# A change to a kernel

A Trainium2 kernel in raw Bass. Each change is traced through the code before it is run; then its result is given, and at the end why.

## The inputs

From the reference program:

~~~python
kernel_name = 'mk_conv_attn_hybrid_d2_conv_nhwc256_r4_ff904c'
~~~

The reference program's inputs, by name, type and shape:

~~~text
x: float32 [2, 16, 16, 64]
L0_conv_in_proj_w: float32 [64, 256]
L0_conv_conv_w: float32 [128, 128, 3, 3]
L0_conv_conv_b: float32 [128]
L0_conv_xproj_w: float32 [192, 128]
L0_conv_dt_w: float32 [4, 128, 16]
L0_conv_dt_b: float32 [4, 128]
L0_conv_A_logs: float32 [4, 128, 16]
L0_conv_Ds: float32 [4, 128]
L0_conv_out_proj_w: float32 [128, 64]
L1_attn_Wq: float32 [64, 64]
L1_attn_bq: float32 [64]
L1_attn_Wk: float32 [64, 64]
L1_attn_bk: float32 [64]
L1_attn_Wv: float32 [64, 64]
L1_attn_bv: float32 [64]
L1_ffn_router_w: float32 [8, 64]
L1_ffn_w1: float32 [8, 682, 64]
L1_ffn_w2: float32 [8, 64, 682]
L1_ffn_w3: float32 [8, 682, 64]
~~~

## The kernel

This version passes the check below. Parts that the changes do not touch are left out, as marked.

~~~python
import concourse.bass as bass
from concourse import mybir
from contextlib import ExitStack
FP32 = mybir.dt.float32
BF16 = mybir.dt.bfloat16
ALU = mybir.AluOpType
ACT = mybir.ActivationFunctionType
AX = mybir.AxisListType
B, H, W, C = 2, 16, 16, 64
L = H * W
T = B * L
P = 128
NT = T // P
D = 2 * C
N = 16
R = 16
K = 4
G = 32
E = 8
HID = 682
BODY = 4
LAG = 5
PAIRS = E // 2
STEPS = -(-2 * HID // P)
SHARED = HID // P
CUT = HID - SHARED * P
GROUPS = SHARED + 1
ORDER = [t for j in range(SHARED) for t in (j, SHARED + 1 + j)] + [SHARED]
TAPS = 9
WARM_UP = 6
FOLDS = 5
FOLD_PAIRS = 3
Z_AT = 3 * N + 6
GATED = 4 * BODY
FOLDED = PAIRS // 2
QK_AT = 3 * N
DELTA_AT = 7
TIMES_AT = [9, N + 2, 2 * N + 2]
PROJECT_AT = [8, N + 2, 2 * N + 2]
TURN_AT = [1, N - 1, N + 12, 2 * N + 12]
SCALED = [11, 13, 15,
# ... lines 42 to 45 left out
SCALE_LEAD = 2
ROWS_FROM = 4
EARLY_PAIRS = 2
DIRECT = 3
ROWS = 6
REACH = 3
WIN = P + 4
NEG = -1.0e30
def hybrid_kernel(nc, x_grp, x_chan, x_tok, in_proj, conv_w, conv_b, xproj, dt_wb, a_logs, d_skip,
                  out_proj, w_qkv, w_router, w_up, w_down, out):
    ctx = ExitStack()
    with ctx:
        def sb(name, shape, dt=FP32):
            return ctx.enter_context(nc.sbuf_tensor(name, shape, dt))
        def sem(name):
            return ctx.enter_context(nc.semaphore(name))
        ps = ctx.enter_context(nc.psum_tensor("ps", [P, 8, 512], FP32))
# ... lines 63 to 83 left out
        wdn = sb("wdn", [P, PAIRS, STEPS + 1, C])
        ident = sb("ident", [P, P])
# ... lines 86 to 104 left out
        delta = sb("delta", [D, K, T])
        du = sb("du", [D, 2, T])
# ... lines 107 to 109 left out
        gated = rings[:].rearrange("p r (q t) -> p (r q) t", q=BODY)
# ... lines 111 to 115 left out
        c_rows = nc.dram_tensor("c_rows", (K, N, T), FP32, kind="Internal").ap()
        yg = sb("yg", [D, T])
        t1 = sb("t1", [P, NT, C])
        t2 = sb("t2", [P, NT, C])
# ... lines 120 to 146 left out
        oh1 = sb("oh1", [P, NT, E])
        oh2 = sb("oh2", [P, NT, E])
        pb2 = sb("pb2", [P, NT, E])
        gate = sb("gate", [P, NT, E])
        si = sb("si", [P, 2, T])
        ysb = sb("ysb", [P, T])
        gy = sb("gy", [P, NT, 2, C])
        acc = sb("acc", [P, NT, 2, C])
        res = sb("res", [P, NT, C])
        stack = sb("stack", [P, C])
        gT = sb("gT", [E, T])
        g_rows = nc.dram_tensor("g_rows", (E, T), FP32, kind="Internal").ap()
        gb = sb("gb", [P, FOLDED, 2, T])
        gmap = sb("gmap", [P, FOLDED, T])
        fdg = sb("fdg", [P, FOLDED, 2, T])
        mixed = sb("mixed", [P, T])
        warm = sb("warm", [P, T], BF16)
        x_in, xc_in, xt_in, win_in, conv_in, prm_in, qkv_in, out_in = (
# ... lines 165 to 174 left out
        shared_zero = sem("shared_zero")
# ... lines 176 to 207 left out
                             "mx_ready", "pr_ready"))
        prT_ready, prT_kept_a, prT_kept_d, o_ready, fd_kept_d, fd_kept_a = (
            sem(n) for n in ("prT_ready", "prT_kept_a", "prT_kept_d", "o_ready", "fd_kept_d", "fd_kept_a"))
        fT_ready, lo_ready, lsub_ready, le_ready = (
            sem(n) for n in ("fT_ready", "lo_ready", "lsub_ready", "le_ready"))
        y_piece, y_turned, half_ready = (sem(n) for n in ("y_piece", "y_turned", "half_ready"))
        acc_set = sem("acc_set")
        stack_set, gate_ready, gT_ready, gT_kept, rows_stored, mixed_ready = (
            sem(n) for n in ("stack_set", "gate_ready", "gT_ready", "gT_kept", "rows_stored", "mixed_ready"))
        gate_in = [sem(f"gate_in{i}") for i in range(FOLDED)]
        map_in = [sem(f"map_in{i}") for i in range(FOLDED)]
        fdg_ready = sem("fdg_ready")
        up_ready, silu_ready, glu_ready, down_done, y_kept, yT_ready, y_added = (
            sem(n) for n in ("up_ready", "silu_ready", "glu_ready", "down_done", "y_kept", "yT_ready",
                             "y_added"))
        def tile_rows(s):
            return min(P, 2 * HID - ORDER[s] * P)
        def row_slot(n):
            return (n - ROWS_FROM) % ROWS
        def row_loads(n):
            return 16 * ((n - ROWS_FROM) // ROWS + 1)
        def groups_through(S):
            return GROUPS * (S // STEPS) + S % STEPS // 2 + 1
        def of_odd(ap, odd):
            return ap.rearrange("p (h o n) -> p h o n", h=K // 2, o=2)[:, :, odd, :]
        block = ctx.enter_context(nc.Block())
        def driven(q):
            return ps[:, BANKS_IN[q], :]
        def wait(eng, s, value):
            if isinstance(value, int) and value <= 0:
                return
            eng.wait_ge(s, value)
        def states_loop(body):
            for k in range(K):
                for i in range(N // BODY):
                    body(k, i)
        BANK_XP, BANK_C, BANK_Y = 2, 4, 6
        BANKS_DT = (7, 4, 5, 2)
        BANK_TURN = 4
        BANKS_IN = (0, 1, 3, 7)
        BANK_XPT, BANK_COMB = 3, 4
        BANK_WINT, BANKS_FOLD, BANK_FILL = 6, (0, 5), 2
        BANK_WARM = 4
        PRM_IN = 16 * 4
        BANK_H, BANK_O = 0, 6
        @block.sync
        def _(sp):
# ... lines 255 to 271 left out
            def load_up(pair):
                for which in range(2):
                    sp.dma_start(wup[which * C:(which + 1) * C, pair], w_up[:, pair, which]).then_inc(up_in[pair], 16)
            def load_down(pair):
                first, second, to = w_down[2 * pair], w_down[2 * pair + 1], wdn[:, pair]
                own = P - CUT
                full = (HID - own) // P
                last = HID - own - full * P
                for dst, src in (
                        (to[:, 0:SHARED, :], first[0:SHARED * P].rearrange("(j p) c -> p j c", p=P)),
                        (to[0:CUT, SHARED, :], first[SHARED * P:HID]),
                        (to[CUT:P, SHARED + 1, :], second[0:own]),
                        (to[:, SHARED + 2:SHARED + 2 + full, :],
                         second[own:own + full * P].rearrange("(j p) c -> p j c", p=P)),
                        (to[0:last, SHARED + 2 + full, :], second[own + full * P:HID])):
                    sp.dma_start(dst, src).then_inc(down_in[pair], 16)
            for pair in range(EARLY_PAIRS):
                load_up(pair)
            sp.wait_ge(shared_zero, 1)
            for pair in range(EARLY_PAIRS):
                load_down(pair)
            for k in range(K):
# ... lines 294 to 296 left out
                for n in range(max(k * N, ROWS_FROM), (k + 1) * N):
                    if n >= ROWS_FROM + ROWS:
                        sp.wait_ge(weighted, n - ROWS + 1)
                    sp.dma_start(cr[:, row_slot(n)], c_rows[k, n % N:n % N + 1].broadcast_to([P, T])).then_inc(row_in[row_slot(n)], 16)
                    if N < n <= 2 * N and n % 8 == 4:
                        load_up(EARLY_PAIRS + (n - N) // 8)
                    if 2 * N < n <= 3 * N and n % 8 == 4:
                        load_down(EARLY_PAIRS + (n - 2 * N) // 8)
            sp.wait_ge(gT_kept, 1)
            sp.dma_start(g_rows, gT[:]).then_inc(rows_stored, 16)
            sp.wait_ge(rows_stored, 16)
            for f in range(FOLDED):
                pair = PAIRS - FOLDED + f
                for e in range(2):
                    row = g_rows[2 * pair + e:2 * pair + e + 1]
                    sp.dma_start(gb[C:2 * C, f, e], row.broadcast_to([C, T])).then_inc(gate_in[f], 16)
                for e, part in ((0, slice(0, CUT)), (1, slice(CUT, P))):
                    row = g_rows[2 * pair + e:2 * pair + e + 1]
                    sp.dma_start(gmap[part, f], row.broadcast_to([part.stop - part.start, T])).then_inc(map_in[f], 16)
            for b in range(B):
                sp.wait_ge(half_ready, b + 1)
                sp.dma_start(out[:, 2 * b:2 * b + 2, :], res[:, 2 * b:2 * b + 2, :]).then_inc(stored, 16)
            sp.wait_ge(stored, 16 * B)
        @block.gpsimd
        def _(pool):
            done = [0]
            def step(ins):
                done[0] += 1
                ins.then_inc(pool_step, 1)
            def wait_steps():
                pool.wait_ge(pool_step, done[0])
# ... lines 328 to 365 left out
            def times_u(k):
                pool.wait_ge(delta_ready, k + 1)
                pool.wait_ge(turned_ready, 1)
                nc.gpsimd.tensor_tensor(du[:, k % 2, :], delta[:, k, :], u[:, k // 2, :], ALU.mult).then_inc(du_ready, 1)
            def body(k, i):
                for q in range(BODY):
                    n = k * N + BODY * i + q
                    if n == K * N - 1:
                        break
                    wait(pool, scanned, n + 1)
                    if n >= ROWS_FROM:
                        pool.wait_ge(row_in[row_slot(n)], row_loads(n))
                    elif q % 2 == 0:
                        pool.wait_ge(c_kept, q // 2 + 1)
                    wait(pool, summed, n - BODY + 1)
                    nc.gpsimd.tensor_tensor(hc[:, q], hs[:, q], cr[:, row_slot(n)] if n >= ROWS_FROM else cs[:, q], ALU.mult).then_inc(weighted, 1)
                    if n in TIMES_AT:
                        times_u(k + 1)
            def by_columns(ap, inner):
                return ap.rearrange(f"p (b {inner}) -> p b w h", b=B, h=H, w=W)
            pool.wait_ge(u_ready, 1)
# ... lines 387 to 396 left out
            for f in range(FOLDED):
                for e in range(2):
                    pool.wait_ge(gate_in[f], 32)
                    nc.gpsimd.tensor_tensor(fdg[C:2 * C, f, e], fd[C:2 * C], gb[C:2 * C, f, e], ALU.mult).then_inc(fdg_ready, 1)
        @block.scalar
        def _(act):
# ... lines 403 to 410 left out
            act.wait_ge(winT_ready, 1)
            nc.scalar.activation(w_inT[:], ps[:, BANK_WINT, 0:C], ACT.Copy).then_inc(winT_kept, 1)
            nc.scalar.preload_act_table_set("exp_and_others")
            act.wait_ge(fold_ready, 1)
            nc.scalar.activation(w_fold[:, 0:FOLD_PAIRS].rearrange("p j o -> p (j o)"), ps[:, BANKS_FOLD[0], 0:FOLD_PAIRS * D],
                                 ACT.Copy).then_inc(fold_kept, 1)
            act.wait_ge(xpT_ready, K // 2)
            nc.scalar.activation(w_xpT[:].rearrange("r h c -> r (h c)"), ps[0:2 * R, BANK_XPT, 0:K // 2 * D], ACT.Copy).then_inc(xpT_kept, 1)
            act.wait_ge(fold_ready, 2)
            nc.scalar.activation(w_fold[:, FOLD_PAIRS], ps[:, BANKS_FOLD[1], 0:D], ACT.Copy).then_inc(fold_kept, 1)
# ... lines 421 to 426 left out
            def keep_rows(k):
                act.wait_ge(proj_ready, k + 1)
                wait(act, rows_out, 16 * k)
                nc.scalar.activation(cb[:], ps[0:2 * N, BANK_XP, :], ACT.Copy).then_inc(rows_kept, 1)
            def keep_part(k, part):
                if part == 0:
                    keep_rows(k)
                else:
                    act.wait_ge(rest_ready, 2 * (k - 1) + part)
                nc.scalar.activation(bc[:, k % 2, :], ps[0:6 * N, BANK_XP, :], ACT.Copy).then_inc(part_kept, 1)
            def softplus(k):
                act.wait_ge(dt_ready, k + 1)
                nc.scalar.activation(delta[:, k, :], ps[:, BANKS_DT[k], :], ACT.Softplus, bias=b_dt[:, k:k + 1]).then_inc(delta_ready, 1)
            def scale_state(n):
                j, k = SCALED.index(n), n // N
                act.wait_ge(bt_kept, 1)
                act.wait_ge(dut_kept, k + 1)
                if j >= 2:
                    act.wait_ge(b_ready, SCALED[j - 2] + 1)
                for t in range(NT):
                    last = nc.scalar.activation(scaled[:, j % 2, t, :], du_tok[:, k % 2, t, :], ACT.Copy,
                                                scale=b_tok[:, t, k // 2, k % 2 * N + n % N:k % 2 * N + n % N + 1])
                last.then_inc(scaled_ready, 1)
# ... lines 450 to 453 left out
            def body(k, i):
# ... lines 455 to 457 left out
                for q in range(BODY):
                    n = k * N + BODY * i + q
                    wait(act, scanned, n - BODY + 1)
                    col = BODY * i + q
                    nc.scalar.activation(da[:, q, :, 1:L],
# ... lines 463 to 467 left out
                    if q % 2 and n < ROWS_FROM:
                        two = slice(q - 1, q + 1)
                        act.wait_ge(c_ready, q // 2 + 1)
                        nc.scalar.activation(cs[:, two], ps[:, BANK_C:BANK_C + 2, :], ACT.Copy).then_inc(c_kept, 1)
                    if n - 1 in TURN_AT:
                        j = TURN_AT.index(n - 1)
                        act.wait_ge(dut_ready, j + 1)
                        nc.scalar.activation(du_tok[:, j % 2].rearrange("p t d -> p (t d)"), ps[:, BANK_TURN if j else BANK_XP, :],
                                             ACT.Copy).then_inc(dut_kept, 1)
                    elif n == 4:
                        act.wait_ge(bt_ready, 2)
                        nc.scalar.activation(b_tok[:].rearrange("p t h n -> p (t h n)"), ps[:, BANK_XP, 0:NT * 4 * N],
                                             ACT.Copy).then_inc(bt_kept, 1)
                    for k_next, first in zip(range(1, K), PROJECT_AT):
                        if n - first in (1, 3, 5):
# ... lines 483 to 493 left out
                    if n == QK_AT + 1:
                        act.wait_ge(wqkT_ready, 2)
                        nc.scalar.activation(wqkT[:].rearrange("d j c -> d (j c)"), ps[0:C, BANK_XP, 0:2 * (C + 1)],
                                             ACT.Copy).then_inc(wqkT_kept, 1)
                    elif n == QK_AT + 3:
                        act.wait_ge(wqk_ready, 1)
# ... lines 500 to 510 left out
            act.wait_ge(tnT_ready, 2)
            nc.scalar.activation(tnT[0:C, L:T], ps[0:C, 3, 0:L], ACT.Copy).then_inc(tnT_kept_a, 1)
            act.wait_ge(qk_ready, 2)
            nc.scalar.activation(qk[:, L:T], ps[0:C + 1, 2, 0:L], ACT.Copy).then_inc(qk_kept_a, 1)
            for t in range(NT):
                act.wait_ge(mx_ready, t // 2 + 1)
# ... lines 517 to 519 left out
            act.wait_ge(prT_ready, NT)
            nc.scalar.activation(prT[:, NT - 1], ps[:, NT - 1, 0:2 * P], ACT.Copy).then_inc(prT_kept_a, 1)
            nc.scalar.preload_act_table_set("sqrt_and_others")
            act.wait_ge(var_ready, 2 * NT)
            nc.scalar.activation(sd[:], mv[:, :, 1], ACT.Sqrt, bias=eps[:]).then_inc(sdt_ready, 1)
            nc.scalar.preload_act_table_set("silu_and_others")
            act.wait_ge(fT_ready, 2)
            nc.scalar.activation(fd[:, L:T], ps[:, 7, 0:L], ACT.Copy).then_inc(fd_kept_a, 1)
            def keep_pair(pair):
                act.wait_ge(down_done, GROUPS * (pair + 1))
                wait(act, yT_ready, pair)
                nc.scalar.activation(ysb[:], ps[:, BANK_O + pair % 2, :], ACT.Copy).then_inc(y_kept, 1)
            for pair in range(PAIRS):
                for s in range(STEPS):
                    S = STEPS * pair + s
                    rows = tile_rows(s)
                    act.wait_ge(up_ready, S + 1)
                    wait(act, glu_ready, S - 1)
                    nc.scalar.activation(si[0:rows, S % 2, :], ps[0:rows, BANK_H + 2 * (S % 3), :],
                                         ACT.Silu).then_inc(silu_ready, 1)
                    if S == 7:
                        nc.scalar.preload_act_table_set("exp_and_others")
                        act.wait_ge(lsub_ready, 1)
                        nc.scalar.activation(le[:], lo[:], ACT.Exp).then_inc(le_ready, 1)
                        nc.scalar.preload_act_table_set("silu_and_others")
                    if 0 < pair <= PAIRS - FOLDED and s == 4:
                        keep_pair(pair - 1)
                    if S == 13:
                        act.wait_ge(gT_ready, 1)
                        nc.scalar.activation(gT[:], ps[0:E, 7, :], ACT.Copy).then_inc(gT_kept, 1)
            act.wait_ge(down_done, GROUPS * PAIRS)
            act.wait_ge(yT_ready, PAIRS - FOLDED)
            for b in range(B):
                one = slice(b * L, (b + 1) * L)
                nc.scalar.activation(ysb[:, one], ps[:, BANK_O, one], ACT.Copy).then_inc(y_piece, 1)
        @block.vector
        def _(dve):
            done = [0]
            def chain(ins):
                done[0] += 1
                ins.then_inc(dve_step, 1)
                dve.wait_ge(dve_step, done[0])
# ... lines 562 to 578 left out
            def rows_of_17(b):
                at = xc[:, b * L:b * L + 1]
                return bass.AP(tensor=at.tensor, offset=at.offset, ap=[[T + 1, 2 * C], [W, H], [1, W + 1]])
            for b in range(B):
                nc.vector.tensor_scalar(x_col[:, b, 1:H + 1, 0:W + 1], rows_of_17(b), mr_c[:, b, 0:1], mr_c[:, b, 1:2],
                                        ALU.subtract, ALU.mult).then_inc(col_set, 1)
            dve.wait_ge(col_set, B)
            nc.vector.memset(x_col[0:C, :, 1:H + 1, 0:1], 0.0).then_inc(xn_ready, 1)
            nc.vector.memset(x_col[C:2 * C, :, 1:H + 1, W:W + 1], 0.0).then_inc(xn_ready, 1)
            for b in range(B):
                for copy in range(2):
                    half, first = slice(copy * C, (copy + 1) * C), b * L + 1 - copy
                    last = nc.vector.tensor_scalar(x_row[half, b, 1 - copy:1 - copy + H, 1:W + 1],
                                                   xc[half, first:first + L].rearrange("p (h w) -> p h w", h=H),
                                                   mr_c[half, b, 0:1], mr_c[half, b, 1:2], ALU.subtract, ALU.mult)
                last.then_inc(xrow_ready, 1)
            nc.vector.memset(wdn[:, :, SHARED:SHARED + 2, :], 0.0).then_inc(shared_zero, 1)
            nc.vector.memset(da[:, :, :, 0:1], 0.0).then_inc(da_zero, 1)
            nc.vector.memset(tnT[C:C + 1, :], 1.0).then_inc(tnT_kept, 1)
            nc.vector.memset(v[:, :, C:C + 1], 1.0).then_inc(v_ones, 1)
            def keep_comb(half):
                at = 2 * half * D
                nc.vector.tensor_copy(w_comb[:, 2 * half], ps[:, BANK_COMB, at:at + D]).then_inc(comb_kept, 1)
                nc.vector.tensor_copy(w_comb[:, 2 * half + 1, ::-1], ps[:, BANK_COMB, at + D:at + 2 * D]).then_inc(comb_kept, 1)
# ... lines 603 to 606 left out
            for half in range(K // 2):
                chain(nc.vector.tensor_scalar(d_cross[:, half, :], ident[:], dsk[:, 2 * half:2 * half + 1], None, ALU.mult))
                nc.vector.scalar_tensor_tensor(d_cross[:, half, :], flip[:], dsk[:, 2 * half + 1:2 * half + 2],
                                               d_cross[:, half, :], ALU.mult, ALU.add).then_inc(diag_ready, 1)
            def step(ins):
                done[0] += 1
                ins.then_inc(dve_step, 1)
                return done[0]
            def body(k, i):
                if i == 0:
                    dve.wait_ge(du_ready, k + 1)
                def times_b(q):
                    n = k * N + BODY * i + q
                    if n in SCALED:
                        return
                    dve.wait_ge(b_ready, n + 1)
                    nc.vector.tensor_tensor(driven(q), driven(q), du[:, k % 2, :], ALU.mult).then_inc(b_used, 1)
                def scan(q):
                    n = k * N + BODY * i + q
                    dve.wait_ge(da_ready, n + 1)
                    if n in SCALED:
                        dve.wait_ge(b_ready, n + 1)
                    else:
                        dve.wait_ge(b_used, n + 1 - sum(m < n for m in SCALED))
                    wait(dve, weighted, n - BODY + 1)
                    nc.vector.tensor_tensor_scan(hs[:, q, :], da[:, q].rearrange("p b l -> p (b l)"),
                                                 driven(q), 0.0, ALU.mult, ALU.add).then_inc(scanned, 1)
                if k == 0 and i == 1:
                    dve.wait_ge(aexp_ready, 2)
                    nc.vector.tensor_scalar(of_odd(a_neg[:], 1), of_odd(a_exp[:], 1), -1.0, None, ALU.mult).then_inc(aneg_ready, 1)
                times_b(0)
                for q in range(1, BODY):
# ... lines 639 to 641 left out
            dve.wait_ge(aexp_ready, 1)
            nc.vector.tensor_scalar(of_odd(a_neg[:], 0), of_odd(a_exp[:], 0), -1.0, None, ALU.mult).then_inc(aneg_ready, 1)
            dve.wait_ge(bT_ready, 1)
            nc.vector.tensor_copy(b_dt[:], ps[:, BANK_Y, 0:K]).then_inc(bdt_kept, 1)
# ... lines 646 to 657 left out
            dve.wait_ge(summed, K * N - BODY)
            nc.vector.tensor_tensor(hc[:, BODY - 1], hs[:, BODY - 1], cr[:, row_slot(K * N - 1)], ALU.mult).then_inc(last_weighted, 1)
            dve.wait_ge(y_ready, 1)
            dve.wait_ge(z_done, 1)
            for b in range(B):
                one = slice(b * L, (b + 1) * L)
                nc.vector.tensor_tensor(yg[:, one], ps[:, BANK_Y, one], zs[:, one], ALU.mult).then_inc(yg_ready, 1)
            dve.wait_ge(xt_in, 16)
            def over(ap, n):
                return ap.unsqueeze(2).broadcast_to([P, ap.shape[1], n])
            def statistics(src, t):
                return step(nc.vector.bn_stats(st[:, t, :], src[:, t, :]))
            def layer_norm(src, turn, last):
                dve.wait_ge(dve_step, last)
                for t in range(NT):
                    aggregated = nc.vector.bn_aggr(mv[:, t, :], st[:, t, :])
                    aggregated.then_inc(var_ready, 1)
                dve.wait_ge(var_ready, NT * turn)
                chain(nc.vector.tensor_tensor(dm[:], src[:], over(mv[:, :, 0], C), ALU.subtract))
                dve.wait_ge(sdt_ready, turn)
                chain(nc.vector.reciprocal(rs[:], sd[:]))
                for b in range(B):
                    two = slice(2 * b, 2 * b + 2)
                    if turn == 1:
                        normed = nc.vector.tensor_tensor(tn[:, two], dm[:, two], rs[:, two].unsqueeze(2).broadcast_to([P, 2, C]),
                                                         ALU.mult)
                    else:
                        normed = nc.vector.tensor_tensor(
                            tn2[:, two], dm[:, two].unsqueeze(2).broadcast_to([P, 2, 2, C]),
                            rs[:, two].unsqueeze(2).unsqueeze(3).broadcast_to([P, 2, 2, C]), ALU.mult)
                    normed.then_inc(tn_ready, 1)
# ... lines 689 to 717 left out
                dve.wait_ge(dve_step, normed)
                for t in (2 * b, 2 * b + 1):
                    last = statistics(t2, t)
            layer_norm(t2, 2, last)
            dve.wait_ge(fT_ready, 1)
            nc.vector.tensor_copy(fd[:, 0:L], ps[:, 6, 0:L]).then_inc(fd_kept_d, 1)
            nc.vector.tensor_copy(acc[:, :, 0, :], t2[:]).then_inc(acc_set, 1)
            nc.vector.memset(acc[:, :, 1, :], 0.0).then_inc(acc_set, 1)
            def router_max():
                lps = ps[:, 7, 0:NT * E].rearrange("p (t e) -> p t e", t=NT)
                dve.wait_ge(lo_ready, NT)
                chain(nc.vector.tensor_reduce(g1[:], lps, AX.X, ALU.max))
                nc.vector.tensor_tensor(lo[:], lps, over(g1[:], E), ALU.subtract).then_inc(lsub_ready, 1)
            ranks = rank[:].unsqueeze(1).broadcast_to([P, NT, E])
            def softmax():
                dve.wait_ge(le_ready, 1)
                chain(nc.vector.tensor_reduce(g2[:], le[:], AX.X, ALU.add))
                chain(nc.vector.reciprocal(g3[:], g2[:]))
                chain(nc.vector.tensor_tensor(pb[:], le[:], over(g3[:], E), ALU.mult))
            def gate_step(S):
                if S == 7:
                    softmax()
                    chain(nc.vector.tensor_reduce(m1[:], pb[:], AX.X, ALU.max))
                    chain(nc.vector.tensor_tensor(key[:], pb[:], over(m1[:], E), ALU.is_equal))
                elif S == 8:
                    chain(nc.vector.tensor_tensor(key[:], key[:], ranks, ALU.mult))
                    chain(nc.vector.tensor_reduce(g1[:], key[:], AX.X, ALU.max))
                elif S == 9:
                    chain(nc.vector.tensor_tensor(oh1[:], key[:], over(g1[:], E), ALU.is_equal))
                    chain(nc.vector.scalar_tensor_tensor(pb2[:], oh1[:], -4.0, pb[:], ALU.mult, ALU.add))
                elif S == 10:
                    chain(nc.vector.tensor_reduce(m2[:], pb2[:], AX.X, ALU.max))
                    chain(nc.vector.tensor_tensor(key[:], pb2[:], over(m2[:], E), ALU.is_equal))
                elif S == 11:
                    chain(nc.vector.tensor_tensor(key[:], key[:], ranks, ALU.mult))
                    chain(nc.vector.tensor_reduce(g1[:], key[:], AX.X, ALU.max))
                elif S == 12:
                    chain(nc.vector.tensor_tensor(oh2[:], key[:], over(g1[:], E), ALU.is_equal))
                    chain(nc.vector.tensor_tensor(oh1[:], oh1[:], oh2[:], ALU.add))
                    chain(nc.vector.tensor_tensor(g2[:], m1[:], m2[:], ALU.add))
                    chain(nc.vector.tensor_scalar(g2[:], g2[:], 1e-9, None, ALU.add))
                    chain(nc.vector.reciprocal(g3[:], g2[:]))
                    chain(nc.vector.tensor_tensor(pb[:], pb[:], over(g3[:], E), ALU.mult))
                    nc.vector.tensor_tensor(gate[:], oh1[:], pb[:], ALU.mult).then_inc(gate_ready, 1)
                    dve.wait_ge(gate_ready, 1)
            def add_pair(pair):
                dve.wait_ge(yT_ready, pair + 1)
                g_ap = gate[:, :, 2 * pair:2 * pair + 2].unsqueeze(3).broadcast_to([P, NT, 2, C])
                nc.vector.tensor_tensor(gy[:], ps[:, BANK_O + pair % 2, :].rearrange("p (t e c) -> p t e c", t=NT, e=2),
                                        g_ap, ALU.mult).then_inc(y_added, 1)
                dve.wait_ge(y_added, 2 * pair + 1)
                nc.vector.tensor_tensor(acc[:], acc[:], gy[:], ALU.add).then_inc(y_added, 1)
                dve.wait_ge(y_added, 2 * pair + 2)
            nc.vector.tensor_tensor(stack[:], ident[:, 0:C], ident[:, C:2 * C], ALU.add).then_inc(stack_set, 1)
            dve.wait_ge(acc_set, 2)
            for pair in range(PAIRS):
                for s in range(STEPS):
                    S = STEPS * pair + s
                    rows = tile_rows(s)
                    linear = ps[0:rows, BANK_H + 2 * (S % 3) + 1, :]
                    f = pair - (PAIRS - FOLDED)
                    if f >= 0 and ORDER[s] == SHARED:
                        dve.wait_ge(up_ready, S + 1)
                        dve.wait_ge(map_in[f], 32)
                        nc.vector.tensor_tensor(mixed[0:rows], linear, gmap[0:rows, f], ALU.mult).then_inc(mixed_ready, 1)
                        dve.wait_ge(mixed_ready, f + 1)
                        linear = mixed[0:rows]
                    dve.wait_ge(silu_ready, S + 1)
                    if S >= GATED:
                        dve.wait_ge(down_done, groups_through(S - GATED))
                    nc.vector.tensor_tensor(gated[0:rows, S % GATED, :], linear, si[0:rows, S % 2, :], ALU.mult).then_inc(glu_ready, 1)
                    if S == 2:
                        router_max()
                    gate_step(S)
                    if 0 < pair <= PAIRS - FOLDED and s == 7:
                        add_pair(pair - 1)
                    if pair == PAIRS - 1 and s == 3:
                        chain(nc.vector.tensor_tensor(t1[:], acc[:, :, 0, :], acc[:, :, 1, :], ALU.add))
            for b in range(B):
                two = slice(2 * b, 2 * b + 2)
                dve.wait_ge(y_turned, b + 1)
                nc.vector.tensor_tensor(res[:, two], ps[:, b, 0:2 * C].rearrange("p (t c) -> p t c", t=2), t1[:, two],
                                        ALU.add).then_inc(half_ready, 1)
        @block.tensor
        def _(pe):
            def keep_warm(count, bank=BANK_WARM):
                for _ in range(count):
                    nc.tensor.matmul(ps[:, bank, :], warm[:, 0:P], warm[:], start=True, stop=True)
# ... lines 806 to 808 left out
            pe.wait_ge(pool_step, 7)
            nc.tensor.transpose(ps[:, BANK_WINT, 0:C], w_in[:, 0:D], ident[0:C, 0:C]).then_inc(winT_ready, 1)
            keep_warm(3, BANK_FILL)
            pe.wait_ge(mr_ready, 1)
# ... lines 813 to 815 left out
            last.then_inc(mrc_ready, 1)
            def fold(bank, copy, taps, n):
                return nc.tensor.matmul(ps[copy * C:(copy + 1) * C, bank, 0:n * D], w_inT[:], w_conv[:, taps, :], start=True, stop=True)
            def combine(half):
                nc.tensor.matmul(ps[:, BANK_COMB, 2 * half * D:2 * (half + 1) * D], w_xpT[:, half, :],
                                 w_dt[:, 2 * half:2 * half + 2, :].rearrange("r k d -> r (k d)"), start=True,
                                 stop=True).then_inc(comb_ready, 1)
            pe.wait_ge(winT_kept, 1)
            pe.wait_ge(conv_in, 16)
            fold(BANKS_FOLD[0], 0, slice(0, TAPS, 3), FOLD_PAIRS)
            fold(BANKS_FOLD[0], 1, slice(1, TAPS, 3), FOLD_PAIRS).then_inc(fold_ready, 1)
            pe.wait_ge(xp_in, 16)
            for half in range(K // 2):
                nc.tensor.transpose(ps[0:2 * R, BANK_XPT, half * D:(half + 1) * D], w_xp[:, half, 0:2 * R], ident[:]).then_inc(xpT_ready, 1)
            pe.wait_ge(conv2_in, 16)
            fold(BANKS_FOLD[1], 0, slice(2, TAPS, 6), 2)
            fold(BANKS_FOLD[1], 1, slice(5, 6), 1).then_inc(fold_ready, 1)
            pe.wait_ge(dt_in, 32)
            pe.wait_ge(xpT_kept, 1)
# ... lines 835 to 844 left out
            pe.wait_ge(prm_in, PRM_IN)
            nc.tensor.matmul(ps[:, BANK_Y, 0:K], b_rows[:], ident[0:K, 0:K], start=True, stop=True).then_inc(bT_ready, 1)
            pe.wait_ge(comb_kept, 2)
            combine(1)
            def project(k):
                nc.tensor.matmul(ps[0:6 * N, BANK_XP, :], w_rep[:, k, :], u[:, k // 2, :], start=True,
                                 stop=True).then_inc(proj_ready, 1)
            def take_off(k, part):
                pe.wait_ge(part_kept, 3 * k + part)
                nc.tensor.matmul(ps[0:6 * N, BANK_XP, :], minus[:, 6 * N * (part - 1):6 * N * part],
                                 bc[:, k % 2, :], start=False, stop=True, skip_group_check=True).then_inc(rest_ready, 1)
            def dt_product(k):
                nc.tensor.matmul(ps[:, BANKS_DT[k], :], w_comb[:, k, :], u[:, k // 2, :], start=True,
                                 stop=True).then_inc(dt_ready, 1)
            def skip(half):
                nc.tensor.matmul(ps[:, BANK_Y, :], d_cross[:, half, :], u[:, half, :], start=(half == 0), stop=False)
            def sum_state(q, n):
                last_state = n == K * N - 1
                if last_state:
                    pe.wait_ge(last_weighted, 1)
                else:
                    pe.wait_ge(weighted, n + 1)
                nc.tensor.matmul(ps[:, BANK_Y, :], (flip if n // N % 2 else ident)[:], hc[:, q % BODY, :], start=False,
                                 stop=last_state).then_inc(y_ready if last_state else summed, 1)
            def turn_scaled(n):
                j = SCALED.index(n)
                pe.wait_ge(scaled_ready, j + 1)
                for t in range(NT):
                    last = nc.tensor.transpose(driven(n % BODY)[:, t * P:(t + 1) * P], scaled[:, j % 2, t, :], ident[:])
                last.then_inc(b_ready, 1)
            def b_by_token(half):
                pe.wait_ge(dut_kept, 1)
                for t in range(NT):
                    at = (2 * t + half) * 2 * N
                    last = nc.tensor.matmul(ps[:, BANK_XP, at:at + 2 * N], u[:, half, t * P:(t + 1) * P],
                                            w_xp[:, half, 2 * R:2 * R + 2 * N], start=True, stop=True)
                last.then_inc(bt_ready, 1)
            def turn_du(k):
                pe.wait_ge(du_ready, k + 1)
                for t in range(NT):
                    last = nc.tensor.transpose(ps[:, BANK_TURN if k else BANK_XP, t * P:(t + 1) * P], du[:, k % 2, t * P:(t + 1) * P],
                                               ident[:])
                last.then_inc(dut_ready, 1)
            def spread_b(k, n):
                nc.tensor.matmul(driven(n % BODY), sel_row[:, n % N:n % N + 1].broadcast_to([6 * N, D]), bc[:, k % 2, :],
                                 start=True, stop=True).then_inc(b_ready, 1)
            def body(k, i):
                if i == 0 and k:
                    pe.wait_ge(part_kept, 3 * (k + 1))
                for q in range(BODY):
                    n = k * N + BODY * i + q
                    if n >= BODY:
                        wait(pe, scanned, n - BODY + 1)
                        if n in SCALED:
                            turn_scaled(n)
# ... lines 900 to 951 left out
            def transpose_qk():
                pe.wait_ge(part_kept, 3 * K)
                pe.wait_ge(qkv_in, 32)
                for j in range(2):
                    nc.tensor.transpose(ps[0:C, BANK_XP, j * (C + 1):(j + 1) * (C + 1)], wqkv[:, j, :],
                                        ident[0:C + 1, 0:C + 1]).then_inc(wqkT_ready, 1)
            def merge_qk():
                pe.wait_ge(wqkT_kept, 1)
                nc.tensor.matmul(ps[0:C + 1, BANK_XP, 2 * P:2 * P + C + 1], wqkT[:, 0, :], wqkT[:, 1, :], start=True,
                                 stop=True).then_inc(wqk_ready, 1)
            pe.wait_ge(u_ready, 1)
            def direct(bank, column):
                return nc.tensor.matmul(ps[:, bank, :], w_rep[:, 0, column:column + 1].broadcast_to([D, D]), u[:, 0, :],
                                        start=True, stop=True)
# ... lines 966 to 1051 left out
            def router():
                for t in range(NT):
                    nc.tensor.matmul(ps[:, 7, t * E:(t + 1) * E], fd[0:C, t * P:(t + 1) * P], w_rt[:], start=True,
                                     stop=True).then_inc(lo_ready, 1)
            def ups(pair, s):
                S = STEPS * pair + s
                rows, at = tile_rows(s), ORDER[s] * P
                wait(pe, glu_ready, S - 2)
                f = pair - (PAIRS - FOLDED)
                e = int(ORDER[s] > SHARED)
                for which in range(2):
# ... lines 1063 to 1067 left out
                    last = nc.tensor.matmul(ps[0:rows, BANK_H + 2 * (S % 3) + which, :], weights[:, at:at + rows],
                                            tokens, start=True, stop=True)
                last.then_inc(up_ready, 1)
            def downs(pair, j):
                pe.wait_ge(glu_ready, STEPS * pair + min(2 * j + 2, STEPS))
                first = j == 0 and pair <= PAIRS - FOLDED
                bank = BANK_O + (pair % 2 if pair < PAIRS - FOLDED else 0)
                last_group = j == GROUPS - 1 and (pair < PAIRS - FOLDED or pair == PAIRS - 1)
                if j == 0:
                    pe.wait_ge(down_in[pair], 16 * 5)
                    if first:
                        wait(pe, y_added, 2 * (pair - 2) + 1)
                    if pair == 1:
                        pe.wait_ge(gT_kept, 1)
                    pe.wait_ge(lsub_ready, 1)
                for e in range(2):
                    s = min(2 * j + e, STEPS - 1)
                    rows = tile_rows(s)
                    tile = SHARED + e if s == STEPS - 1 else ORDER[s] + e
                    last = nc.tensor.matmul(ps[e * C:(e + 1) * C, bank, :], wdn[0:rows, pair, tile, :],
                                            gated[0:rows, (STEPS * pair + s) % GATED, :], start=first, stop=last_group)
                last.then_inc(down_done, 1)
            def turn_pair(pair):
                pe.wait_ge(y_kept, pair + 1)
                for t in range(NT):
                    last = nc.tensor.transpose(ps[:, BANK_O + pair % 2, t * P:(t + 1) * P], ysb[:, t * P:(t + 1) * P],
                                               ident[:])
                last.then_inc(yT_ready, 1)
            pe.wait_ge(fd_kept_d, 1)
            pe.wait_ge(fd_kept_a, 1)
            for pair in range(PAIRS):
                pe.wait_ge(up_in[pair], 32)
                for s in range(STEPS):
                    ups(pair, s)
                    if pair == 0 and s == 1:
                        router()
                    if pair and s == 1:
                        for j in range(GROUPS // 2, GROUPS):
                            downs(pair - 1, j)
                    if STEPS * pair + s == 13:
                        pe.wait_ge(gate_ready, 1)
                        for t in range(NT):
                            last = nc.tensor.transpose(ps[0:E, 7, t * P:(t + 1) * P], gate[:, t, :], ident[:])
                        last.then_inc(gT_ready, 1)
                    if s == 7:
                        if 0 < pair <= PAIRS - FOLDED:
                            turn_pair(pair - 1)
                        for j in range(GROUPS // 2):
                            downs(pair, j)
            for j in range(GROUPS // 2, GROUPS):
                downs(PAIRS - 1, j)
            pe.wait_ge(stack_set, 1)
            for b in range(B):
                pe.wait_ge(y_piece, b + 1)
                for t in (2 * b, 2 * b + 1):
                    last = nc.tensor.matmul(ps[:, b, (t % 2) * C:(t % 2 + 1) * C], ysb[:, t * P:(t + 1) * P], stack[:], start=True,
                                            stop=True)
                last.then_inc(y_turned, 1)
def kernel(**inputs):
# ... lines 1127 to 1153 left out
    for name, a in laid.items():
        a = _np.ascontiguousarray(a)
        arrays[f"{name}_dram"] = a
        args.append(nc.dram_tensor(f"{name}_dram", a.shape, _mybir.dt.from_np(a.dtype), kind="ExternalInput").ap())
    args.append(nc.dram_tensor("out_dram", (P, NT, C), _mybir.dt.float32, kind="ExternalOutput").ap())
# ... lines 1159 to 1162 left out
~~~

## The check

Each version is built for the chip and then run in the instruction-level simulator with its race detector on. The run must end, and the outputs must be finite and agree with the reference within bounds. A version can fail by a data race, a semaphore race, a deadlock, NaN or inf, wrong values, a read of memory that it has not written, or a refusal by the build. The simulator fills memory that was never written with NaN and refuses most reads of bytes that still belong to an earlier tile.

## Change 1, to the kernel above

~~~diff
--- before.py
+++ after.py
@@ -150,12 +150,12 @@
         gate = sb("gate", [P, NT, E])
         si = sb("si", [P, 2, T])
         ysb = sb("ysb", [P, T])
-        gy = sb("gy", [P, NT, 2, C])
-        acc = sb("acc", [P, NT, 2, C])
         res = sb("res", [P, NT, C])
         stack = sb("stack", [P, C])
-        gT = sb("gT", [E, T])
-        g_rows = nc.dram_tensor("g_rows", (E, T), FP32, kind="Internal").ap()
+        gT = sb("gT", [NT * E, P])
+        g_rows = nc.dram_tensor("g_rows", (NT, E, P), FP32, kind="Internal").ap()
+        gq = delta[:, 0:PAIRS - FOLDED]
+        pre, late = du[:, 0], du[:, 1]
         gb = sb("gb", [P, FOLDED, 2, T])
         gmap = sb("gmap", [P, FOLDED, T])
         fdg = sb("fdg", [P, FOLDED, 2, T])
@@ -211,15 +211,14 @@
         fT_ready, lo_ready, lsub_ready, le_ready = (
             sem(n) for n in ("fT_ready", "lo_ready", "lsub_ready", "le_ready"))
         y_piece, y_turned, half_ready = (sem(n) for n in ("y_piece", "y_turned", "half_ready"))
-        acc_set = sem("acc_set")
         stack_set, gate_ready, gT_ready, gT_kept, rows_stored, mixed_ready = (
             sem(n) for n in ("stack_set", "gate_ready", "gT_ready", "gT_kept", "rows_stored", "mixed_ready"))
         gate_in = [sem(f"gate_in{i}") for i in range(FOLDED)]
         map_in = [sem(f"map_in{i}") for i in range(FOLDED)]
+        half_in = [sem(f"half_in{i}") for i in range(PAIRS - FOLDED)]
         fdg_ready = sem("fdg_ready")
-        up_ready, silu_ready, glu_ready, down_done, y_kept, yT_ready, y_added = (
-            sem(n) for n in ("up_ready", "silu_ready", "glu_ready", "down_done", "y_kept", "yT_ready",
-                             "y_added"))
+        up_ready, silu_ready, glu_ready, down_done, y_gated = (
+            sem(n) for n in ("up_ready", "silu_ready", "glu_ready", "down_done", "y_gated"))
         def tile_rows(s):
             return min(P, 2 * HID - ORDER[s] * P)
         def row_slot(n):
@@ -280,7 +279,7 @@
                 for dst, src in (
                         (to[:, 0:SHARED, :], first[0:SHARED * P].rearrange("(j p) c -> p j c", p=P)),
                         (to[0:CUT, SHARED, :], first[SHARED * P:HID]),
-                        (to[CUT:P, SHARED + 1, :], second[0:own]),
+                        (to[CUT:P, SHARED + int(pair < PAIRS - FOLDED), :], second[0:own]),
                         (to[:, SHARED + 2:SHARED + 2 + full, :],
                          second[own:own + full * P].rearrange("(j p) c -> p j c", p=P)),
                         (to[0:last, SHARED + 2 + full, :], second[own + full * P:HID])):
@@ -303,16 +302,19 @@
                     if 2 * N < n <= 3 * N and n % 8 == 4:
                         load_down(EARLY_PAIRS + (n - 2 * N) // 8)
             sp.wait_ge(gT_kept, 1)
-            sp.dma_start(g_rows, gT[:]).then_inc(rows_stored, 16)
+            sp.dma_start(g_rows.rearrange("t e p -> (t e) p"), gT[:]).then_inc(rows_stored, 16)
             sp.wait_ge(rows_stored, 16)
+            def gate_row(to, e):
+                row = g_rows[:, e:e + 1, :].rearrange("t o p -> o t p")
+                return to.rearrange("p (t q) -> p t q", t=NT), row.broadcast_to([to.shape[0], NT, P])
             for f in range(FOLDED):
                 pair = PAIRS - FOLDED + f
                 for e in range(2):
-                    row = g_rows[2 * pair + e:2 * pair + e + 1]
-                    sp.dma_start(gb[C:2 * C, f, e], row.broadcast_to([C, T])).then_inc(gate_in[f], 16)
+                    sp.dma_start(*gate_row(gb[C:2 * C, f, e], 2 * pair + e)).then_inc(gate_in[f], 16)
+                for e in range(2):
+                    sp.dma_start(*gate_row(gq[e * C:(e + 1) * C, f], 2 * f + e)).then_inc(half_in[f], 16)
                 for e, part in ((0, slice(0, CUT)), (1, slice(CUT, P))):
-                    row = g_rows[2 * pair + e:2 * pair + e + 1]
-                    sp.dma_start(gmap[part, f], row.broadcast_to([part.stop - part.start, T])).then_inc(map_in[f], 16)
+                    sp.dma_start(*gate_row(gmap[part, f], 2 * pair + e)).then_inc(map_in[f], 16)
             for b in range(B):
                 sp.wait_ge(half_ready, b + 1)
                 sp.dma_start(out[:, 2 * b:2 * b + 2, :], res[:, 2 * b:2 * b + 2, :]).then_inc(stored, 16)
@@ -525,10 +527,6 @@
             nc.scalar.preload_act_table_set("silu_and_others")
             act.wait_ge(fT_ready, 2)
             nc.scalar.activation(fd[:, L:T], ps[:, 7, 0:L], ACT.Copy).then_inc(fd_kept_a, 1)
-            def keep_pair(pair):
-                act.wait_ge(down_done, GROUPS * (pair + 1))
-                wait(act, yT_ready, pair)
-                nc.scalar.activation(ysb[:], ps[:, BANK_O + pair % 2, :], ACT.Copy).then_inc(y_kept, 1)
             for pair in range(PAIRS):
                 for s in range(STEPS):
                     S = STEPS * pair + s
@@ -542,16 +540,9 @@
                         act.wait_ge(lsub_ready, 1)
                         nc.scalar.activation(le[:], lo[:], ACT.Exp).then_inc(le_ready, 1)
                         nc.scalar.preload_act_table_set("silu_and_others")
-                    if 0 < pair <= PAIRS - FOLDED and s == 4:
-                        keep_pair(pair - 1)
                     if S == 13:
                         act.wait_ge(gT_ready, 1)
-                        nc.scalar.activation(gT[:], ps[0:E, 7, :], ACT.Copy).then_inc(gT_kept, 1)
-            act.wait_ge(down_done, GROUPS * PAIRS)
-            act.wait_ge(yT_ready, PAIRS - FOLDED)
-            for b in range(B):
-                one = slice(b * L, (b + 1) * L)
-                nc.scalar.activation(ysb[:, one], ps[:, BANK_O, one], ACT.Copy).then_inc(y_piece, 1)
+                        nc.scalar.activation(gT[:], ps[0:NT * E, 7, 0:P], ACT.Copy).then_inc(gT_kept, 1)
         @block.vector
         def _(dve):
             done = [0]
@@ -592,7 +583,7 @@
                                                    xc[half, first:first + L].rearrange("p (h w) -> p h w", h=H),
                                                    mr_c[half, b, 0:1], mr_c[half, b, 1:2], ALU.subtract, ALU.mult)
                 last.then_inc(xrow_ready, 1)
-            nc.vector.memset(wdn[:, :, SHARED:SHARED + 2, :], 0.0).then_inc(shared_zero, 1)
+            nc.vector.memset(wdn[:, 0:PAIRS - FOLDED, SHARED:SHARED + 2, :], 0.0).then_inc(shared_zero, 1)
             nc.vector.memset(da[:, :, :, 0:1], 0.0).then_inc(da_zero, 1)
             nc.vector.memset(tnT[C:C + 1, :], 1.0).then_inc(tnT_kept, 1)
             nc.vector.memset(v[:, :, C:C + 1], 1.0).then_inc(v_ones, 1)
@@ -721,8 +712,6 @@
             layer_norm(t2, 2, last)
             dve.wait_ge(fT_ready, 1)
             nc.vector.tensor_copy(fd[:, 0:L], ps[:, 6, 0:L]).then_inc(fd_kept_d, 1)
-            nc.vector.tensor_copy(acc[:, :, 0, :], t2[:]).then_inc(acc_set, 1)
-            nc.vector.memset(acc[:, :, 1, :], 0.0).then_inc(acc_set, 1)
             def router_max():
                 lps = ps[:, 7, 0:NT * E].rearrange("p (t e) -> p t e", t=NT)
                 dve.wait_ge(lo_ready, NT)
@@ -760,16 +749,14 @@
                     chain(nc.vector.tensor_tensor(pb[:], pb[:], over(g3[:], E), ALU.mult))
                     nc.vector.tensor_tensor(gate[:], oh1[:], pb[:], ALU.mult).then_inc(gate_ready, 1)
                     dve.wait_ge(gate_ready, 1)
-            def add_pair(pair):
-                dve.wait_ge(yT_ready, pair + 1)
-                g_ap = gate[:, :, 2 * pair:2 * pair + 2].unsqueeze(3).broadcast_to([P, NT, 2, C])
-                nc.vector.tensor_tensor(gy[:], ps[:, BANK_O + pair % 2, :].rearrange("p (t e c) -> p t e c", t=NT, e=2),
-                                        g_ap, ALU.mult).then_inc(y_added, 1)
-                dve.wait_ge(y_added, 2 * pair + 1)
-                nc.vector.tensor_tensor(acc[:], acc[:], gy[:], ALU.add).then_inc(y_added, 1)
-                dve.wait_ge(y_added, 2 * pair + 2)
+            def gate_pair(pair):
+                dve.wait_ge(half_in[pair], 32)
+                dve.wait_ge(down_done, GROUPS * (pair + 1))
+                nc.vector.tensor_tensor(late if pair else pre, ps[:, BANK_O + pair, :], gq[:, pair], ALU.mult).then_inc(y_gated, 1)
+                if pair:
+                    dve.wait_ge(y_gated, 2)
+                    nc.vector.tensor_tensor(pre, pre, late, ALU.add).then_inc(y_gated, 1)
             nc.vector.tensor_tensor(stack[:], ident[:, 0:C], ident[:, C:2 * C], ALU.add).then_inc(stack_set, 1)
-            dve.wait_ge(acc_set, 2)
             for pair in range(PAIRS):
                 for s in range(STEPS):
                     S = STEPS * pair + s
@@ -789,14 +776,17 @@
                     if S == 2:
                         router_max()
                     gate_step(S)
-                    if 0 < pair <= PAIRS - FOLDED and s == 7:
-                        add_pair(pair - 1)
-                    if pair == PAIRS - 1 and s == 3:
-                        chain(nc.vector.tensor_tensor(t1[:], acc[:, :, 0, :], acc[:, :, 1, :], ALU.add))
+                    if pair == PAIRS - FOLDED and s in (2, 5):
+                        gate_pair(s // 3)
+            dve.wait_ge(y_gated, 3)
+            dve.wait_ge(down_done, GROUPS * PAIRS - 1)
+            for b in range(B):
+                one = slice(b * L, (b + 1) * L)
+                nc.vector.tensor_tensor(ysb[:, one], ps[:, BANK_O, one], pre[:, one], ALU.add).then_inc(y_piece, 1)
             for b in range(B):
                 two = slice(2 * b, 2 * b + 2)
                 dve.wait_ge(y_turned, b + 1)
-                nc.vector.tensor_tensor(res[:, two], ps[:, b, 0:2 * C].rearrange("p (t c) -> p t c", t=2), t1[:, two],
+                nc.vector.tensor_tensor(res[:, two], ps[:, b, 0:2 * C].rearrange("p (t c) -> p t c", t=2), t2[:, two],
                                         ALU.add).then_inc(half_ready, 1)
         @block.tensor
         def _(pe):
@@ -1071,12 +1061,11 @@
             def downs(pair, j):
                 pe.wait_ge(glu_ready, STEPS * pair + min(2 * j + 2, STEPS))
                 first = j == 0 and pair <= PAIRS - FOLDED
-                bank = BANK_O + (pair % 2 if pair < PAIRS - FOLDED else 0)
-                last_group = j == GROUPS - 1 and (pair < PAIRS - FOLDED or pair == PAIRS - 1)
+                bank = BANK_O + (pair if pair < PAIRS - FOLDED else 0)
                 if j == 0:
                     pe.wait_ge(down_in[pair], 16 * 5)
-                    if first:
-                        wait(pe, y_added, 2 * (pair - 2) + 1)
+                    if pair == PAIRS - FOLDED:
+                        pe.wait_ge(y_gated, 1)
                     if pair == 1:
                         pe.wait_ge(gT_kept, 1)
                     pe.wait_ge(lsub_ready, 1)
@@ -1085,14 +1074,16 @@
                     rows = tile_rows(s)
                     tile = SHARED + e if s == STEPS - 1 else ORDER[s] + e
                     last = nc.tensor.matmul(ps[e * C:(e + 1) * C, bank, :], wdn[0:rows, pair, tile, :],
-                                            gated[0:rows, (STEPS * pair + s) % GATED, :], start=first, stop=last_group)
+                                            gated[0:rows, (STEPS * pair + s) % GATED, :], start=first,
+                                            stop=j == GROUPS - 1)
                 last.then_inc(down_done, 1)
-            def turn_pair(pair):
-                pe.wait_ge(y_kept, pair + 1)
-                for t in range(NT):
-                    last = nc.tensor.transpose(ps[:, BANK_O + pair % 2, t * P:(t + 1) * P], ysb[:, t * P:(t + 1) * P],
-                                               ident[:])
-                last.then_inc(yT_ready, 1)
+            def shared_downs():
+                pe.wait_ge(glu_ready, STEPS * PAIRS)
+                for f in range(FOLDED):
+                    pair = PAIRS - FOLDED + f
+                    last = nc.tensor.matmul(ps[f * C:(f + 1) * C, BANK_O, :], wdn[:, pair, SHARED, :],
+                                            gated[:, (STEPS * pair + STEPS - 1) % GATED, :], start=False, stop=True)
+                last.then_inc(down_done, 1)
             pe.wait_ge(fd_kept_d, 1)
             pe.wait_ge(fd_kept_a, 1)
             for pair in range(PAIRS):
@@ -1102,20 +1093,17 @@
                     if pair == 0 and s == 1:
                         router()
                     if pair and s == 1:
-                        for j in range(GROUPS // 2, GROUPS):
+                        for j in range(GROUPS // 2, GROUPS - int(pair > PAIRS - FOLDED)):
                             downs(pair - 1, j)
                     if STEPS * pair + s == 13:
                         pe.wait_ge(gate_ready, 1)
-                        for t in range(NT):
-                            last = nc.tensor.transpose(ps[0:E, 7, t * P:(t + 1) * P], gate[:, t, :], ident[:])
-                        last.then_inc(gT_ready, 1)
+                        nc.tensor.transpose(ps[0:NT * E, 7, 0:P], gate[:].rearrange("p t e -> p (t e)"), ident[:]).then_inc(gT_ready, 1)
                     if s == 7:
-                        if 0 < pair <= PAIRS - FOLDED:
-                            turn_pair(pair - 1)
                         for j in range(GROUPS // 2):
                             downs(pair, j)
-            for j in range(GROUPS // 2, GROUPS):
+            for j in range(GROUPS // 2, GROUPS - 1):
                 downs(PAIRS - 1, j)
+            shared_downs()
             pe.wait_ge(stack_set, 1)
             for b in range(B):
                 pe.wait_ge(y_piece, b + 1)
~~~

### Trace

1. The hunks in order.
 - Allocations: `gy` and `acc` go. `gT` becomes [32,128] and `g_rows` (4,8,128). `gq` is a view of `delta[:, 0:2]`; `pre` and `late` are views of `du[:, 0]` and `du[:, 1]`.
 - Semaphores: `acc_set`, `y_kept`, `yT_ready` and `y_added` go; `half_in[0..1]` and `y_gated` come.
 - `load_down`: for pairs 2 and 3 the start of `second` goes to tile 5 instead of 6.
 - Sync: new row layout, plus two loads into `gq` per f.
 - Scalar: `keep_pair` and the final `ysb` copies go; the `gT` copy is [32,128].
 - Vector: the memset covers pairs 0:2; `gate_pair` replaces `add_pair`; the `ysb` sum moves here; `res` adds `t2`.
 - Tensor: bank, start/stop and waits in `downs`; `shared_downs`; one gate transpose; shorter group loops.

2. Constants: STEPS=11, SHARED=5, CUT=42, GROUPS=6, FOLDED=2, GATED=16, ORDER=[0,6,1,7,2,8,3,9,4,10,5]. `own`=86, `full`=596//128=4, `last`=84.

3. Space and names. `gy` and `acc` were 2 KiB each per partition and `gT` shrinks from 2048 to 512 bytes. Nothing new is allocated, so the total falls. Semaphores go down by one.

4. Are all `wdn` bytes written before a read? Pairs 2 and 3: tile 5 gets rows 0:42 from `to[0:CUT, SHARED, :]` and 42:128 from `second[0:own]`, which is all 128 rows. Tiles 7 to 10 and rows 0:84 of 11 are as before. Tile 6 is unwritten; its only reader would be `tile = SHARED + e` at s=10, that is j=5. The loop `range(GROUPS // 2, GROUPS - int(pair > PAIRS - FOLDED))` gives j=3,4,5 at pair=1 and 2 (for pairs 0 and 1), and j=3,4 at pair=3 (for pair 2). The tail gives j=3,4 for pair 3. Tile 6 of pairs 2 and 3 is never read. Pairs 0 and 1 keep the memset, and their loads come after `sp.wait_ge(shared_zero, 1)`.

5. Is the shared tile's sum right? For pairs 2 and 3 the gate is already in `gated` (`fdg` or `mixed` with `gmap`), so both experts may sum into one output. `shared_downs` contracts 128 rows, 42 of the first expert and 86 of the second, into partitions f*64. `stack`, two identities added, sums both halves at the end, so the half chosen does not matter.

6. Do the `gated` slots survive until then? Pair 2, s=10 is S=32, slot 0; the next writer would be S=48, above the last S=43. Pair 3's is S=43, slot 11. The producer check is `glu_ready` >= 44.

7. Counts of `down_done`: 6, 6, 5, 5, 1, total 23. The last vector wait is GROUPS*PAIRS-1=23. `gate_pair` waits for 6 and 12, the exact ends of pairs 0 and 1. `groups_through(S-16)` could be off by the missing group, but its largest argument is 27, giving 12+2+1=15: pair 2's group 2. S=32 asks groups_through(16)=9, pair 1's group 2, which used slot 0. The missing group would enter only past argument 32.

8. PSUM accumulation. Pair 0 uses bank 6, pair 1 bank 7, pairs 2 and 3 bank 6. Start is set at j=0 of pairs 0, 1 and 2, per half e; the two halves are separate quadrants, and the Trainium skill's PSUM page says the bits clear only over the bank and the quadrants written. Pair 3 adds on. Pairs 0 and 1 stop at j=5. The folded group is stopped by `shared_downs`, f=0 on partitions 0:64 and f=1 on 64:128. Both halves are closed before the read.

9. Is bank reuse ordered? Pair 2's j=0 overwrites pair 0's result; `if pair == PAIRS - FOLDED: pe.wait_ge(y_gated, 1)` follows the vector read of bank 6. Bank 7 for pair 1 waits for `gT_kept`, after scalar's read of the gate transpose; `ups` writes banks 0 to 5 only. `gate_pair(1)` reads bank 7 after 12 groups and nobody writes it later. Final products go to banks 0 and 1; their last readers are silu and the product of S=42, before `glu_ready` 44. Vector reads bank 6 for b=1 while PE writes bank 0: different banks.

10. Deadlock. Vector at S=24 waits `half_in[0]` >= 32 and `down_done` >= 6. Sync's chain needs only `gT_kept`, from scalar at S=13, from PE's transpose, from `gate_ready` at S=12. downs(0,5) is issued at pair 1, s=1. At S=27 vector waits for 12; downs(1,5) is issued at pair 2, s=1 (S=23) and needs `glu_ready` 22, already met. PE waits for `y_gated` 1 at S=29, and vector delivers it after S=24. Before that, PE's `ups` for S=27 need `glu_ready` 25, delivered before `gate_pair(0)`. At the end, vector waits for 23 after its last product; PE needs only 44 products. No cycle in the printed lines; the `fdg` wait inside `ups` is left out, but `fdg` depends on `gate_in` and on `fd`, whose copies PE waits for before its loop.

11. Gate layout. The transpose of [128, (t e)] = [128,32] gives ps[0:32, 7, 0:128], rows t*8+e. Stored as "(t e) p", so g_rows[t,e,p] is the gate of token t*128+p. `gate_row` gives [1,4,128] broadcast to [64,4,128], [42,4,128] or [86,4,128], matching the split destination. For `gq`, expert 2f+e on partitions e*64 meets output half e of pair f. Each of `half_in`, `gate_in` and `map_in` gets two loads, and the wait is the full 32. Sync waits for `rows_stored` 16 before reading DRAM.

12. Are `delta` and `du` dead? `delta[:, 0:2]` is read by scalar's decay and by pool in `times_u`; those lead through `da_ready`, `du_ready`, the scans and attention to the gates, then to `gT_kept`. `du` is read by vector's `times_b` and by `turn_du`, whose transposes lead to `dut_kept`, the scaled states, `b_ready` and vector's scans. All precede S=24. Lines 107-109 and 111-115 are left out; another view of these buffers cannot be seen and is not assumed.

13. Same-engine order on vector. `pre` is written (y_gated 1), `late` (2), then `wait_ge(y_gated, 2)` precedes the add, and `wait_ge(y_gated, 3)` precedes the `ysb` sum. Each of these ops has one PSUM and one SBUF input, both starting at partition 0. `ysb` is now written only by vector; PE reads it after `y_piece`.

14. Residual. Before, `acc` began as `t2` plus zeros. Now `t2` is added directly in [P,2,C] slices. No printed line writes `t2` after its statistics, and vector waited for its write (`dve.wait_ge(dve_step, normed)`) before those. The `acc_set` wait guarded only `acc`.

15. Weighing. No fault follows from the printed lines. The riskiest new access is the `gq` load over `delta`, closed by `sp.wait_ge(gT_kept, 1)`, which lies downstream of every printed reader; hidden views of `delta` or `du` remain the doubt. Second is the bank 6 reuse, closed by the `y_gated` wait. The forecast is that the version passes.

Verdict before the run: it passes the check (chance of passing: 88 in 100).

### Result

The version passed the check. It also gave the right result on a Trainium2 chip.

## Why change 1 passed

A near version failed with a data race:

~~~text
PsumBankConflict: PSUM bank conflict (core 0): DVE READ(ps) and the earlier PE WRITE(ps) both use PSUM bank 6, partitions 0-31, and nothing orders them: the earlier instruction is PE instruction #495 and engine DVE is only synchronized with PE instructions through #494.
Prior Instruction I-2662 :  PE Matmult out=[dt.float32@ps_set+3328:[[4096, 64], [1, 256]]] in=[dt.float32@rings_set+256:[[8192, 128], [1, 256]], dt.float32@wdn_set+1856:[[3072, 128], [1, 64]]] start_tensor_calc=False stop_tensor_calc=True tile_size=(128, 64) tile_position=(0, 0) 
[cut]
~~~

From that version to this one:

~~~diff
--- before.py
+++ after.py
@@ -780,7 +780,7 @@
                         gate_pair(s // 3)
             dve.wait_ge(y_gated, 3)
+            dve.wait_ge(down_done, GROUPS * PAIRS - 1)
             for b in range(B):
                 one = slice(b * L, (b + 1) * L)
-                dve.wait_ge(down_done, GROUPS * PAIRS - 1 + b)
                 nc.vector.tensor_tensor(ysb[:, one], ps[:, BANK_O, one], pre[:, one], ALU.add).then_inc(y_piece, 1)
             for b in range(B):
@@ -1080,12 +1080,9 @@
             def shared_downs():
                 pe.wait_ge(glu_ready, STEPS * PAIRS)
-                for b in range(B):
-                    one = slice(b * L, (b + 1) * L)
-                    for f in range(FOLDED):
-                        pair = PAIRS - FOLDED + f
-                        last = nc.tensor.matmul(ps[f * C:(f + 1) * C, BANK_O, one], wdn[:, pair, SHARED, :],
-                                                gated[:, (STEPS * pair + STEPS - 1) % GATED, one], start=False, stop=True,
-                                                skip_group_check=True)
-                    last.then_inc(down_done, 1)
+                for f in range(FOLDED):
+                    pair = PAIRS - FOLDED + f
+                    last = nc.tensor.matmul(ps[f * C:(f + 1) * C, BANK_O, :], wdn[:, pair, SHARED, :],
+                                            gated[:, (STEPS * pair + STEPS - 1) % GATED, :], start=False, stop=True)
+                last.then_inc(down_done, 1)
             pe.wait_ge(fd_kept_d, 1)
             pe.wait_ge(fd_kept_a, 1)
~~~

The tightest place is the final read of bank 6. Vector adds `ps[:, BANK_O, one]` to `pre` just after PE finishes the folded sum there. `down_done` reaches 6+6+5+5+1=23 only after both full-width products of `shared_downs`, and `dve.wait_ge(down_done, GROUPS * PAIRS - 1)` waits for that 23 before either half is read. One increment on the last product covers both, because the TensorE page of the Trainium skill says matmuls complete in program order.

The near version split `shared_downs` by `b` and waited for 23+b. At 23 vector read columns 0:256 of bank 6 while PE went on to columns 256:512. The message names that write: offset 3328 is 6*512+256, `wdn` offset 1856 is pair 2, tile 5, and `rings` offset 256 is the second half of slot 0, so it is f=0, b=1. The vector read is likely the `ysb` sum for b=0, since vector is synchronized through PE #494 and the write is #495. The columns are disjoint, but the deciding rule, in the message and on the PSUM page, goes by bank and 32-partition quadrant: two engines there must be ordered. The page reports such collisions as a hardware error on trn2. The near version on a chip: not run.

The trace in hindsight. Steps 7 and 8 decided it: 23 groups, and "Both halves are closed before the read." Step 7, "would enter only past argument 32": false, it enters at 32 itself, where `groups_through(32)` is 18 but only 17 groups are issued through pair 2; the largest argument, 27, stays clear. Step 13, "Each of these ops has one PSUM and one SBUF input": false, `tensor_tensor(pre, pre, late, ALU.add)` has two SBUF inputs, both starting at partition 0. Step 12 rests on left-out lines for the decay's read of `delta` and for attention, and step 10 for the `fdg` wait. The pass settles the doubt about hidden views of `delta` and `du` for the simulator, and the chip run gave the right result too.

To carry over. When a final PSUM accumulation or its read is split by columns to overlap PE with VectorE, check that the reader's wait covers every PE write to that bank and quadrant that does not itself wait for the read, not only the columns it reads.
